# Four-layer transformer decoder with self-attention, cross-attention and mixture-of-experts blocks

A Trainium2 kernel in Tile, and a series of changes to it. Each change is traced through the code, then its result is given.

The kernel keeps the activations of 448 tokens in `X` and transposed in `xT`, and every block ends in `finish`, which adds the block's output to `X`, normalises each token and, except after the last block, transposes `X` again. In `xattn`, `x_queries` fills rows `:DC` of `qa` for 16 heads, and then `x_top` and `x_softmax` run for 8 batches, with `x_top` one batch ahead. `x_top` puts the maximum score of each query into row `DC` of `qa`, and a row of -1 in `kvT` makes the score matmul subtract it before the `Exp`. TensorE does the matmuls and transposes into two PSUM pools of 3 and 2 slots, while VectorE and ScalarE empty PSUM and share the elementwise work with GpSimd. Tile derives waits from the reads and writes of each tile and gives a slot to a new tile only after the last access to the old one.

## The inputs

The reference program's inputs, by name, type and shape:

~~~text
x: float32 [8, 56, 256]
ctx_512: float32 [8, 1500, 64]
L0_attn_Wq: float32 [256, 2048]
L0_attn_Wk: float32 [256, 1024]
L0_attn_Wv: float32 [256, 1024]
L0_attn_Wg: float32 [256, 8]
L0_attn_Wc: float32 [2048, 256]
L0_attn_bc: float32 [256]
L0_xattn_Wq: float32 [2048, 256]
L0_xattn_w_kc_q: float32 [16, 128, 192]
L0_xattn_w_kc_kv: float32 [16, 128, 64]
L0_xattn_W_qr: float32 [16, 192, 64]
L0_xattn_W_kr: float32 [16, 64, 64]
L0_xattn_Wo: float32 [256, 2048]
L0_ffn_w_router: float32 [256, 128]
L0_ffn_w_gate: float32 [256, 1024]
L0_ffn_w_up: float32 [256, 1024]
L0_ffn_w_down: float32 [128, 256]
L0_ffn_amplitudes: float32 [128, 8, 2]
L0_ffn_expert_scale: float32 [128]
L0_ffn_shared_w_gate: float32 [256, 256]
L0_ffn_shared_w_up: float32 [256, 256]
L0_ffn_shared_w_down: float32 [256, 256]
L1_attn_q_weight: float32 [256, 256]
L1_attn_k_weight: float32 [256, 256]
L1_attn_v_weight: float32 [256, 256]
L1_attn_o_weight: float32 [256, 256]
L1_attn_q_bias: float32 [256]
L1_attn_k_bias: float32 [256]
L1_attn_v_bias: float32 [256]
L1_attn_o_bias: float32 [256]
L1_xattn_Wq: float32 [256, 256]
L1_xattn_Wkv_expand: float32 [512, 64]
L1_xattn_Wout: float32 [256, 256]
L1_ffn_router_w: float32 [16, 256]
L1_ffn_router_bias: float32 [16]
L1_ffn_Wu: float32 [16, 256, 128]
L1_ffn_Wg: float32 [16, 256, 128]
L1_ffn_Wd: float32 [16, 128, 256]
L1_ffn_Su: float32 [1, 256, 256]
L1_ffn_Sg: float32 [1, 256, 256]
L1_ffn_Sd: float32 [1, 256, 256]
L2_attn_q_w: float32 [256, 256]
L2_attn_kv_w: float32 [128, 256]
L2_attn_c_w: float32 [256, 256]
L2_xattn_Wq: float32 [2048, 256]
L2_xattn_w_kc_q: float32 [16, 128, 192]
L2_xattn_w_kc_kv: float32 [16, 128, 64]
L2_xattn_W_qr: float32 [16, 192, 64]
L2_xattn_W_kr: float32 [16, 64, 64]
L2_xattn_Wo: float32 [256, 2048]
L2_ffn_gate_w: float32 [8, 256]
L2_ffn_w_gate: float32 [8, 128, 256]
L2_ffn_w_up: float32 [8, 128, 256]
L2_ffn_w_down: float32 [8, 256, 128]
L2_ffn_sh_gate: float32 [256, 256]
L2_ffn_sh_up: float32 [256, 256]
L2_ffn_sh_down: float32 [256, 256]
L2_ffn_se_gate_w: float32 [1, 256]
L3_attn_norm_w: float32 [256]
L3_attn_wq: float32 [2048, 256]
L3_attn_wk: float32 [2048, 256]
L3_attn_wv: float32 [2048, 256]
L3_attn_wo: float32 [256, 2048]
L3_attn_qA: float32 [16, 256]
L3_attn_qB: float32 [2048, 16]
L3_attn_kA: float32 [16, 256]
L3_attn_kB: float32 [2048, 16]
L3_attn_vA: float32 [16, 256]
L3_attn_vB: float32 [2048, 16]
L3_attn_oA: float32 [16, 2048]
L3_attn_oB: float32 [256, 16]
L3_xattn_Wq: float32 [2048, 256]
L3_xattn_w_kc_q: float32 [16, 128, 192]
L3_xattn_w_kc_kv: float32 [16, 128, 64]
L3_xattn_W_qr: float32 [16, 192, 64]
L3_xattn_W_kr: float32 [16, 64, 64]
L3_xattn_Wo: float32 [256, 2048]
L3_ffn_router_w: float32 [8, 256]
L3_ffn_wg: float32 [8, 256, 176]
L3_ffn_wu: float32 [8, 256, 176]
L3_ffn_wd: float32 [8, 176, 256]
L3_ffn_sg: float32 [256, 352]
L3_ffn_su: float32 [256, 352]
L3_ffn_sd: float32 [352, 256]
~~~

## The kernel

This version passes the check below. Parts that the changes do not touch are left out, as marked.

~~~python
from contextlib import ExitStack
import numpy as np
import concourse.bass as bass
import concourse.tile as tile
from concourse import bass_isa, mybir
from concourse._compat import with_exitstack
F32 = mybir.dt.float32
U32 = mybir.dt.uint32
AF = mybir.ActivationFunctionType
ALU = mybir.AluOpType
AX = mybir.AxisListType
PSUM = bass.MemoryType.PSUM
NB, S, D = 8, 56, 256
T = NB * S
TT = 112
NT = T // TT
L, DC = 1500, 64
LC, NLC = 125, 12
NQ = 16 * S
NEG = -1.0e30
LN_EPS = 1e-5
ROUND = 12582912.0
CONST_COLS = {}
def _consts():
    f = np.float32
    parts = {}
    parts["ident"] = np.eye(128, dtype=f)
    t = np.arange(TT)
    same = (t[:, None] // S) == (t[None, :] // S)
    upto = t[None, :] <= t[:, None]
    parts["m_causal"] = np.where(same & upto, 0.0, NEG).astype(f)
    parts["m_causal_t"] = np.ascontiguousarray(parts["m_causal"].T)
    parts["m_block"] = np.where(same, 0.0, NEG).astype(f)
    parts["cumsum"] = (same & (t[:, None] <= t[None, :])).astype(f)
    p = np.arange(128)
    parts["hm8"] = (p[:, None] // 8 == np.arange(16)[None, :]).astype(f)
    parts["hm16"] = (p[:, None] // 16 == np.arange(8)[None, :]).astype(f)
    parts["iota"] = np.broadcast_to(np.arange(128, dtype=f), (128, 128))
    parts["ones"] = np.ones((128, 128), f)
    def tables(n, dim):
        inv = (f(1.0) / f(10000.0) ** (np.arange(0, dim, 2, dtype=f) / f(dim))).astype(f)
        ang = (np.arange(n, dtype=f)[:, None] * inv[None, :]).astype(f)
        return np.sin(ang).astype(f), np.cos(ang).astype(f)
    sin, cos = (np.repeat(a, 2, axis=-1) for a in tables(S, 192))
    parts["xq_cos"] = np.concatenate([cos[:, :96].T, cos[:, 96:].T], axis=1)
# ... lines 46 to 48 left out
    parts["r2_cos"] = cos[:, pair].T
    parts["r2_sin"] = sin[:, pair].T * np.where(p % 2 == 0, -1.0, 1.0).astype(f)[:, None]
    half = 64
    theta = (f(1.0) / f(10000.0) ** (np.arange(half, dtype=f) / f(half))).astype(f)
    ang = (np.arange(S, dtype=f)[:, None] * theta[None, :]).astype(f)
    ang = np.concatenate([ang, ang], axis=-1)
    parts["r3_cos"] = np.cos(ang).astype(f).T
    parts["r3_sin"] = np.sin(ang).astype(f).T * np.where(p < half, -1.0, 1.0).astype(f)[:, None]
    cols, at = [], 0
    for name, a in parts.items():
# ... lines 59 to 65 left out
    def chunked(a):
        return a.reshape(NLC, LC, DC).transpose(1, 0, 2).reshape(LC, NLC * DC)
    rope = np.concatenate([chunked(cos), chunked(sin)], axis=1)
    return np.concatenate(cols, axis=1).astype(f), rope.astype(f)
CONSTS, KV_ROPE = _consts()
def _rows(a):
    n = a.shape[0] // 128
    return a.reshape(n, 128, -1).transpose(1, 0, 2).reshape(128, -1)
def _beside(*arrays):
    out = []
    for a in arrays:
        a = np.asarray(a)
        a = a.reshape(a.shape[0], -1)
        if a.shape[0] < 128:
            a = np.concatenate([a, np.zeros((128 - a.shape[0], a.shape[1]), a.dtype)])
        out.append(a)
    return np.ascontiguousarray(np.concatenate(out, axis=1))
def _pack(i):
    w = {}
    w["x"] = i["x"].reshape(NT, TT, D).transpose(1, 0, 2)
    ctx = i["ctx_512"]
    w["ctx"] = ctx.reshape(NB, NLC, LC, DC).transpose(2, 0, 1, 3)
    p = "L0_attn_"
    w["l0a_1"] = _rows(i[p + "Wq"])
    w["l0a_2"] = _beside(_rows(i[p + "Wk"]), _rows(i[p + "Wv"]))
    w["l0a_3"] = _rows(i[p + "Wc"])
    w["l0a_s"] = _beside(_rows(i[p + "Wg"]), i[p + "bc"][None, :])
    for n in (0, 2, 3):
        p = f"L{n}_xattn_"
        if n == 3:
            w[f"l{n}x_1"] = _rows(i[p + "Wq"])
            w[f"l{n}x_2"] = i[p + "w_kc_q"].transpose(2, 0, 1).reshape(2, 96, 16 * 128).transpose(1, 0, 2).reshape(96, -1)
        else:
            w[f"l{n}x_1"] = _rows(i[p + "Wq"].T)
            w[f"l{n}x_2"] = i[p + "w_kc_q"].transpose(1, 0, 2).reshape(128, -1)
# ... lines 101 to 107 left out
    w["l0f_s"] = _beside(
        _rows(i[p + "w_router"]), i[p + "w_down"], _rows(i[p + "shared_w_gate"]), _rows(i[p + "shared_w_up"]),
        _rows(i[p + "shared_w_down"]), i[p + "amplitudes"], i[p + "expert_scale"][:, None],
    )
    p = "L1_attn_"
    names = [p + n + "_weight" for n in "qkvo"]
    w["l1a_1"] = _beside(*[_rows(i[n]) for n in names], *[_rows(i[n].T) for n in names])
    w["l1a_s"] = _beside(
        _rows(i[p + "q_bias"][:, None]), _rows(i[p + "k_bias"][:, None]), i[p + "v_bias"][None, :], i[p + "o_bias"][None, :]
    )
    p = "L1_xattn_"
    kv = i[p + "Wkv_expand"]
    w["l1x_s"] = _beside(
        _rows(i[p + "Wq"].T), _rows(i[p + "Wout"].T), kv[:D].T, kv[D:].T, ctx[:, :S].transpose(2, 0, 1).reshape(DC, T)
    )
    p = "L1_ffn_"
# ... lines 124 to 130 left out
    p = "L2_attn_"
    q, kv = i[p + "q_w"], i[p + "kv_w"]
    k = np.repeat(kv[:64].reshape(4, 1, 16, D), 4, axis=1).reshape(D, D)
    def swapped(a):
        return a.reshape(D // 2, 2, D)[:, ::-1].reshape(D, D)
    w["l2a_1"] = _beside(
        *[_rows(a.T) for a in (q, swapped(q), k, swapped(k))], _rows(kv[64:].T), _rows(i[p + "c_w"].T)
    )
    p = "L2_ffn_"
# ... lines 140 to 147 left out
    def spread(blocks, axis):
        out = []
        for n, a in enumerate(blocks):
            out.append(a)
            if n < 2:
                out.append(np.zeros_like(a))
        return np.concatenate(out, axis=axis)
    w["l3a_s1"] = spread([i[p + k].T for k in ("qB", "kB", "vB")], 0)
    w["l3a_s2"] = _beside(
        _rows(spread([i[p + k].T for k in ("qA", "kA", "vA")], 1)), _rows(i[p + "norm_w"][:, None]),
        _rows(i[p + "oA"].T), i[p + "oB"].T,
    )
# ... lines 160 to 168 left out
    w["kv_rope"] = KV_ROPE
    return {k: np.ascontiguousarray(v) for k, v in w.items()}
class Decoder:
    def __init__(self, ctx, tc, ins, out):
        self.tc, self.nc, self.ins, self.out = tc, tc.nc, ins, out
        pool = lambda name, bufs, **k: ctx.enter_context(tc.tile_pool(name=name, bufs=bufs, **k))
        self.cpool = pool("consts", 1)
        self.wpool = pool("weights", 4)
        self.small = pool("small", 2)
        self.ps2 = pool("ps2", 3, space=PSUM)
        self.ps1 = pool("ps1", 2, space=PSUM)
        nc = self.nc
        self.C = self.cpool.tile([128, CONSTS.shape[1]], F32, name="consts")
        nc.scalar.dma_start(self.C, ins["consts"])
        self.X = self.cpool.tile([TT, NT, D], F32, name="X")
        nc.sync.dma_start(self.X, ins["x"])
        self.xT = self.cpool.tile([128, 2, T], F32, name="xT")
        self.kv = self.cpool.tile([LC, NB, NLC, DC + 1], F32, name="kv_tok")
        self.loaded = {}
        self.ident = self.const("ident")
        self.ones = self.const("ones")
    def const(self, name):
        at, rows, cols = CONST_COLS[name]
        return self.C[:rows, at : at + cols]
    def bank2(self, name):
        return self.ps2.tile([128, 2, 512], F32, tag="ps2", name=name)
    def bank(self, name):
        return self.ps1.tile([128, 512], F32, tag="ps1", name=name)
    def load(self, *names):
        for name in names:
            src = self.ins[name]
            rows, cols = src.shape
            if "_s" in name:
                t = self.wpool.tile([128, 2080], F32, tag="ws", bufs=2, name=name)
            else:
                t = self.wpool.tile([128, 4096], F32, tag="w16", name=name)
            self.nc.sync.dma_start(t[:rows, :cols], src)
            self.loaded[name] = t[:rows, :cols]
    def fields(self, name, *cols):
        t, at, out = self.loaded.pop(name), 0, []
        for c in cols:
            out.append(t[:, at : at + c])
            at += c
        assert at == t.shape[1], (name, at, t.shape)
        return out
    def mm(self, out, terms):
        for n, (lhsT, rhs) in enumerate(terms):
            self.nc.tensor.matmul(out, lhsT, rhs, start=n == 0, stop=n == len(terms) - 1)
    def tok(self, t):
        return slice(t * TT, (t + 1) * TT)
    def transpose_x(self, src, dst, scale=None):
        nc = self.nc
        for c in range(2):
            ps = self.bank("ps_xT")
            for t in range(NT):
                nc.tensor.transpose(ps[:, self.tok(t)], src[:, t, c * 128 : (c + 1) * 128], self.ident[:TT, :TT])
            if scale is None:
                nc.scalar.copy(dst[:, c, :], ps[:, :T])
            else:
                nc.scalar.mul(dst[:, c, :], ps[:, :T], scale[:, c : c + 1])
    def rsqrt(self, v, eps, name):
        nc = self.nc
        a, r, e = (self.small.tile([TT, NT], F32, tag=f"rs{n}", name=f"{name}{n}") for n in range(3))
        nc.vector.tensor_scalar_add(a, v, eps)
        nc.scalar.activation(r, a, AF.Sqrt)
        nc.vector.reciprocal(r, r)
        nc.vector.tensor_tensor(e, a, r, ALU.mult)
        nc.vector.tensor_tensor(e, e, r, ALU.mult)
        nc.vector.tensor_scalar(e, e, -0.5, 1.5, ALU.mult, ALU.add)
        nc.vector.tensor_tensor(r, r, e, ALU.mult)
        return r
    def finish(self, terms_of, twice=False, last=False):
        nc = self.nc
        mv = self.small.tile([TT, NT, 2], F32, tag="mv", name="mv")
        X = self.X
        for t in range(NT):
            ps = self.bank("ps_y")
            self.mm(ps[:TT, :D], terms_of(t))
            if twice:
                nc.vector.scalar_tensor_tensor(X[:, t, :], X[:, t, :], 2.0, ps[:TT, :D], ALU.mult, ALU.add)
            else:
                nc.vector.tensor_tensor(X[:, t, :], X[:, t, :], ps[:TT, :D], ALU.add)
            st = self.small.tile([TT, 6], F32, tag="st", name="st")
            nc.vector.bn_stats(st, X[:, t, :])
            nc.vector.bn_aggr(mv[:, t, :], st)
        r = self.rsqrt(mv[:, :, 1], LN_EPS, "rstd")
        for t in range(NT):
            nc.vector.tensor_scalar(X[:, t, :], X[:, t, :], mv[:, t, 0:1], r[:, t : t + 1], ALU.subtract, ALU.mult)
        if last:
            nc.sync.dma_start(self.out, X)
        else:
            self.transpose_x(X, self.xT)
    def expanded(self, pool, n):
        sel = pool.tile([n, n, 128], F32, name="sel")
        self.nc.vector.tensor_copy(sel, self.ident[:n, :n].unsqueeze(2).to_broadcast([n, n, 128]))
        return sel
    def context(self):
        nc, tc = self.nc, self.tc
        nc.gpsimd.memset(self.kv[:, :, :, DC : DC + 1], 1.0)
        with tc.tile_pool(name="ctx", bufs=2) as pool:
            tab = pool.tile([LC, 2, NLC, DC], F32, bufs=1, name="kv_tab")
            nc.scalar.dma_start(tab, self.ins["kv_rope"].rearrange("p (a c d) -> p a c d", a=2, c=NLC))
            h = DC // 2
            for b in range(NB):
                raw = pool.tile([LC, NLC, DC], F32, name="raw")
                nc.scalar.dma_start(raw, self.ins["ctx"][:, b])
                rot = pool.tile([LC, NLC, DC], F32, name="rot")
                nc.gpsimd.tensor_tensor(rot[:, :, :h], raw[:, :, h:], tab[:, 1, :, :h], ALU.mult)
                nc.gpsimd.tensor_tensor(rot[:, :, h:], raw[:, :, :h], tab[:, 1, :, h:], ALU.mult)
                nc.gpsimd.tensor_tensor(raw, raw, tab[:, 0], ALU.mult)
                nc.gpsimd.tensor_tensor(self.kv[:, b, :, :DC], raw, rot, ALU.add)
    def l0_attn(self):
        nc, tc, ident = self.nc, self.tc, self.ident
        (wq,) = self.fields("l0a_1", 4096)
        wk, wv = self.fields("l0a_2", 2048, 2048)
        (wc,) = self.fields("l0a_3", 4096)
        wg, bc = self.fields("l0a_s", 16, D)
        wq, wk, wv, wg = (a.rearrange("p (k n) -> p k n", k=2) for a in (wq, wk, wv, wg))
        wc = wc.rearrange("p (k n) -> p k n", k=16)
        xT = self.xT
        with tc.tile_pool(name="l0a", bufs=2) as pool:
            yT = pool.tile([128, 16, T], F32, bufs=1, name="yT")
            sel = self.expanded(pool, 8)
            ps = self.bank("ps_g")
            g = ps[:TT, :32].rearrange("p (t h) -> p t h", t=NT)
            for t in range(NT):
                self.mm(g[:, t, :], [(xT[:, c, self.tok(t)], wg[:, c, :]) for c in range(2)])
            z = pool.tile([TT, 32], F32, bufs=1, name="z")
            nc.vector.tensor_scalar_add(z, ps[:TT, :32], 6.906768)
            e = pool.tile([TT, 32], F32, bufs=1, name="e")
            nc.scalar.activation(e, z, AF.Abs)
            nc.scalar.activation(e, e, AF.Exp, scale=-1.0)
            nc.scalar.activation(e, e, AF.Ln, bias=1.0)
            lg = pool.tile([TT, NT, 8], F32, bufs=1, name="lg")
# ... lines 303 to 306 left out
            by_tok = pool.tile([TT, NT, 8], F32, bufs=1, name="by_tok")
# ... lines 308 to 311 left out
            by_head = pool.tile([8, T], F32, bufs=1, name="by_head")
            nc.scalar.copy(by_head, ps[:8, :T])
            maskT = self.const("m_causal_t").unsqueeze(1).to_broadcast([TT, NT, TT])
            for h in range(8):
# ... lines 316 to 319 left out
                q = pool.tile([128, 2, T], F32, name="q")
# ... lines 321 to 323 left out
                k = pool.tile([128, T], F32, name="k")
# ... lines 325 to 331 left out
                v = pool.tile([TT, NT, 128], F32, name="v")
                nc.scalar.copy(v.rearrange("p t d -> p (t d)"), vps[:TT])
                dps = self.bank("ps_d")
                self.mm(dps[:TT, :T], [(sel[:, h, :TT], by_head), (ident[:TT, :TT], maskT)])
                dec = pool.tile([TT, NT, TT], F32, name="dec")
                nc.vector.tensor_tensor(
# ... lines 338 to 345 left out
                a = pool.tile([TT, NT, 2, TT], F32, name="a")
# ... lines 347 to 357 left out
                rec = pool.tile([TT, 8], F32, name="rec")
                nc.vector.tensor_scalar_add(rec, nps[:TT, :8], 1e-6)
                nc.vector.reciprocal(rec, rec)
                y = pool.tile([TT, 8, 128], F32, name="y")
                nc.vector.tensor_tensor(
                    y, yps[:TT].rearrange("p r (t d) -> p (r t) d", d=128), rec.unsqueeze(2).to_broadcast([TT, 8, 128]), ALU.mult
                )
                tps = self.bank2("ps_yT")
                for n in range(8):
                    nc.tensor.transpose(tps[:, n // NT, self.tok(n % NT)], y[:, n, :], ident[:TT, :TT])
                nc.scalar.copy(yT[:, 2 * h : 2 * h + 2, :], tps[:, :, :T])
            self.finish(
                lambda t: [(yT[:, n, self.tok(t)], wc[:, n, :]) for n in range(16)] + [(self.ones[:1, :TT], bc[:1, :])]
            )
    def xattn(self, n):
        nc, tc, ident, xT = self.nc, self.tc, self.ident, self.xT
        (wq,) = self.fields(f"l{n}x_1", 4096)
        (kcq,) = self.fields(f"l{n}x_2", 4096 if n == 3 else 3072)
        qrT, krT = self.fields(f"l{n}x_3", 3072, 1024)
        (wo,) = self.fields(f"l{n}x_4", 4096)
        (kckv,) = self.fields(f"l{n}x_s", 1024)
        wo = wo.rearrange("p (h n) -> p h n", h=16)
        qrT = qrT.rearrange("p (h q) -> p h q", h=16)
        krT = krT.rearrange("p (h d) -> p h d", h=16)
        kckv = kckv.rearrange("p (h d) -> p h d", h=16)
        wqk = self.wpool.tile([128, 2, 16, DC], F32, tag="wqk", bufs=1, name="wqk")
        for half in range(2):
            ps = self.bank2("ps_wqk")
            for h in range(16):
                self.mm(
                    ps[:96, h // 8, (h % 8) * DC : (h % 8 + 1) * DC],
                    [(qrT[:, h, half * 96 : (half + 1) * 96], krT[:, h, :])],
                )
            nc.vector.tensor_copy(wqk[:96, half].rearrange("p (u h) d -> p u (h d)", u=2), ps[:96])
        wm = self.wpool.tile([128, 8, D], F32, tag="wm", bufs=1, name="wm")
        for quarter in range(4):
            ps = self.bank("ps_wm")
            for j in range(2):
                for odd in range(2):
                    h = 4 * quarter + 2 * j + odd
                    self.mm(ps[odd * DC : (odd + 1) * DC, j * D : (j + 1) * D], [(kckv[:, h, :], wo[:, h, :])])
            nc.vector.tensor_copy(wm[:, 2 * quarter : 2 * quarter + 2, :].rearrange("p j n -> p (j n)"), ps)
        with tc.tile_pool(name="xa", bufs=1) as outer:
            qa = outer.tile([DC + 1, NB, 16, S], F32, name="qa")
            cc = outer.tile([128, 8, T], F32, name="cc")
            with tc.tile_pool(name="xq", bufs=2) as pool:
                self.x_queries(n, pool, wq, kcq, wqk, qa)
            with tc.tile_pool(name="xs", bufs=2) as pool:
                kvT = self.x_top(0, pool, qa)
                for b in range(NB):
                    ahead = self.x_top(b + 1, pool, qa) if b + 1 < NB else None
                    self.x_softmax(b, pool, qa, kvT, cc)
                    kvT = ahead
            self.finish(lambda t: [(cc[:, j, self.tok(t)], wm[:, j, :]) for j in range(8)])
    def x_queries(self, n, pool, wq, kcq, wqk, qa):
        nc, xT = self.nc, self.xT
        def by_batch(a):
            return a.rearrange("p (b s) -> p b s", b=NB)
        if n == 3:
            wq = wq.rearrange("p (h c) -> p h c", h=16)
            kcq = kcq.rearrange("p (q h k) -> p q h k", q=2, h=16)
            m2 = pool.tile([128, 16, DC], F32, bufs=1, name="m2")
            ps = self.bank2("ps_m2")
            for h in range(16):
                self.mm(
                    ps[:, h // 8, (h % 8) * DC : (h % 8 + 1) * DC],
                    [(kcq[:, half, h, :], wqk[:96, half, h, :]) for half in range(2)],
                )
            nc.vector.tensor_copy(m2.rearrange("p (u h) d -> p u (h d)", u=2), ps)
            m3 = pool.tile([128, 2, 16 * DC], F32, bufs=1, name="m3")
            for c in range(2):
                ps = self.bank2("ps_m3")
                for h in range(16):
                    self.mm(
                        ps[:, h // 8, (h % 8) * DC : (h % 8 + 1) * DC], [(wq[:, h, c * 128 : (c + 1) * 128], m2[:, h, :])]
                    )
                nc.scalar.copy(m3[:, c, :].rearrange("p (u d) -> p u d", u=2), ps)
            for pair in range(8):
                ps = self.bank("ps_qk")
                self.mm(ps[:, :T], [(m3[:, c, pair * 128 : (pair + 1) * 128], xT[:, c, :]) for c in range(2)])
                nc.scalar.copy(qa[:DC, :, 2 * pair, :], by_batch(ps[:DC, :T]))
                nc.vector.tensor_copy(qa[:DC, :, 2 * pair + 1, :], by_batch(ps[DC:, :T]))
            return
        wq = wq.rearrange("p (c n) -> p c n", c=2)
        kcq = kcq.rearrange("p (h q) -> p h q", h=16)
        def table(name):
            return self.const(name).rearrange("p (a s) -> p a s", a=2).unsqueeze(2).to_broadcast([96, 2, NB, S])
        cos, sin = table("xq_cos"), table("xq_sin")
        def rotated(h):
            ps = self.bank("ps_qh")
            self.mm(ps[:, :T], [(wq[:, c, h * 128 : (h + 1) * 128], xT[:, c, :]) for c in range(2)])
            qh = pool.tile([128, T], F32, name="qh")
            nc.scalar.copy(qh, ps[:, :T])
            big = self.bank2("ps_big")
            for half in range(2):
                self.mm(big[:96, half, :T], [(kcq[:, h, half * 96 : (half + 1) * 96], qh)])
            view = big[:96, :, :T].rearrange("p a (b s) -> p a b s", b=NB)
            rope = pool.tile([96, 2, T], F32, bufs=3, name="rope")
            turn = pool.tile([96, 2, T], F32, name="turn")
            nc.vector.tensor_tensor(rope.rearrange("p a (b s) -> p a b s", b=NB), view, cos, ALU.mult)
            nc.vector.tensor_tensor(turn.rearrange("p a (b s) -> p a b s", b=NB), view, sin, ALU.mult)
            for half in range(2):
                nc.gpsimd.tensor_tensor(rope[:, half, :], rope[:, half, :], turn[:, 1 - half, :], ALU.add)
            return rope
        rope = rotated(0)
        for h in range(16):
            ahead = rotated(h + 1) if h < 15 else None
            ps = self.bank("ps_qk")
            self.mm(ps[:DC, :T], [(wqk[:96, half, h, :], rope[:, half, :]) for half in range(2)])
            nc.scalar.copy(qa[:DC, :, h, :], by_batch(ps[:DC, :T]))
            rope = ahead
    def x_top(self, b, pool, qa):
        nc, ident, kv = self.nc, self.ident, self.kv
        q = qa[:, b].rearrange("p h s -> p (h s)")
        kvT = pool.tile([DC + 1, L], F32, name="kvT")
        nc.gpsimd.memset(kvT[DC : DC + 1, :], -1.0)
        for g in range(3):
            ps = self.bank("ps_kvT")
            for j in range(4):
                nc.tensor.transpose(ps[:DC, j * LC : (j + 1) * LC], kv[:, b, 4 * g + j, :DC], ident[:LC, :LC])
            nc.scalar.copy(kvT[:DC, g * 4 * LC : (g + 1) * 4 * LC], ps[:DC, : 4 * LC])
        top2 = pool.tile([128, 7, 2], F32, name="top2")
        for i in range(7):
            for half in range(2):
                ps = self.bank2("ps_top")
                for j in range(2):
                    at = (2 * half + j) * 375
                    self.mm(ps[:, j, :375], [(q[:DC, i * 128 : (i + 1) * 128], kvT[:DC, at : at + 375])])
                nc.vector.tensor_reduce(top2[:, i, half : half + 1], ps[:, :, :375], AX.XY, ALU.max)
        top = pool.tile([128, 7], F32, name="top")
        nc.vector.tensor_reduce(top, top2, AX.X, ALU.max)
        ps = self.bank2("ps_row")
        row = ps.rearrange("p u n -> p (u n)")
        for i in range(7):
            self.mm(row[:1, i * 128 : (i + 1) * 128], [(top[:, i : i + 1], ident)])
        nc.scalar.copy(q[DC : DC + 1, :], row[:1, :NQ])
        return kvT
    def x_softmax(self, b, pool, qa, kvT, cc):
        nc, ident, kv = self.nc, self.ident, self.kv
        SPLIT = ((0, 512), (512, 384))
        q = qa[:, b].rearrange("p h s -> p (h s)")
        acc = self.bank2("ps_acc").rearrange("p u n -> p (u n)")
        for c in range(NLC):
            ps = self.bank2("ps_sc").rearrange("p u n -> p (u n)")
            for at, n in SPLIT:
                self.mm(ps[:LC, at : at + n], [(kvT[:, c * LC : (c + 1) * LC], q[:, at : at + n])])
            e = pool.tile([LC, NQ], F32, bufs=3, name="e")
            nc.scalar.activation(e, ps[:LC, :NQ], AF.Exp)
            for at, n in SPLIT:
                nc.tensor.matmul(
                    acc[: DC + 1, at : at + n], kv[:, b, c, :], e[:, at : at + n], start=c == 0, stop=c == NLC - 1
                )
        num = pool.tile([DC, NQ], F32, bufs=1, name="num")
        nc.vector.tensor_copy(num, acc[:DC, :NQ])
        tot = pool.tile([1, NQ], F32, bufs=1, name="tot")
        nc.scalar.copy(tot, acc[DC : DC + 1, :NQ])
        ps = self.bank("ps_sum")
        for i in range(7):
            self.mm(ps[:, i : i + 1], [(tot[:, i * 128 : (i + 1) * 128], self.ones[:1, 0:1])])
        inv = pool.tile([128, 7], F32, name="inv")
        nc.vector.reciprocal(inv, ps[:, :7])
        inv64 = pool.tile([128, 7, DC], F32, bufs=1, name="inv64")
        nc.gpsimd.tensor_copy(inv64, inv.unsqueeze(2).to_broadcast([128, 7, DC]))
        ps = self.bank2("ps_inv").rearrange("p u n -> p (u n)")
        for i in range(7):
            self.mm(ps[:DC, i * 128 : (i + 1) * 128], [(inv64[:, i, :], ident)])
        num = num.rearrange("p (j o s) -> p j o s", o=2, s=S)
        den = ps[:DC, :NQ].rearrange("p (j o s) -> p j o s", o=2, s=S)
        for odd in range(2):
            nc.vector.tensor_tensor(
                cc[odd * DC : (odd + 1) * DC, :, b * S : (b + 1) * S], den[:, :, odd, :], num[:, :, odd, :], ALU.mult
            )
    def router(self, pool, w, n, k, eps=0.0, bias=None, best_of_scores=False):
        nc, xT, ident = self.nc, self.xT, self.ident
        small = lambda name, *shape: pool.tile([TT, *shape], F32, bufs=1, name=name)
        ps = self.bank("ps_lg")
        for t in range(NT):
            self.mm(ps[:TT, t * n : (t + 1) * n], [(xT[:, c, self.tok(t)], w[:, c, :]) for c in range(2)])
        lg, e = small("lg", NT, n), small("ex", NT, n)
        nc.vector.tensor_copy(lg.rearrange("p t n -> p (t n)"), ps[:TT, : NT * n])
        mx, r = small("mx", NT), small("r", NT)
        wide = lambda a: a.unsqueeze(2).to_broadcast([TT, NT, n])
        nc.vector.tensor_reduce(mx, lg, AX.X, ALU.max)
        nc.vector.tensor_tensor(e, lg, wide(mx), ALU.subtract)
        nc.scalar.activation(e, e, AF.Exp)
        nc.vector.tensor_reduce(r, e, AX.X, ALU.add)
        nc.vector.reciprocal(r, r)
        nc.vector.tensor_tensor(e, e, wide(r), ALU.mult)
        order = e if best_of_scores else lg
        if bias is not None:
            nc.vector.tensor_tensor(lg, lg, bias[:TT].unsqueeze(1).to_broadcast([TT, NT, n]), ALU.add)
        m8, f8 = small("m8", NT, 8), small("f8", NT, 8)
        i8 = pool.tile([TT, NT, 8], U32, bufs=1, name="i8")
        for t in range(NT):
# ... lines 552 to 554 left out
        iota = self.const("iota")[:TT, :n].unsqueeze(1).to_broadcast([TT, NT, n])
        chosen, one = small("chosen", NT, n), small("one", NT, n)
        for j in range(k):
            at = f8[:, :, j : j + 1].to_broadcast([TT, NT, n])
            nc.vector.tensor_tensor(chosen if j == 0 else one, iota, at, ALU.is_equal)
            if j:
                nc.vector.tensor_tensor(chosen, chosen, one, ALU.add)
        nc.vector.tensor_tensor(e, e, chosen, ALU.mult)
        nc.vector.tensor_reduce(r, e, AX.X, ALU.add)
        if eps:
            nc.vector.tensor_scalar_add(r, r, eps)
        nc.vector.reciprocal(r, r)
        nc.vector.tensor_tensor(e, e, wide(r), ALU.mult)
        ps = self.bank("ps_comb")
        for t in range(NT):
            nc.tensor.transpose(ps[:n, self.tok(t)], e[:, t, :], ident[:TT, :TT])
        comb = pool.tile([n, T], F32, bufs=1, name="comb")
        nc.scalar.copy(comb, ps[:n, :T])
        return comb
    def glu(self, pool, out, gate, up, factor=None):
        nc, m = self.nc, out.shape[0]
# ... lines 576 to 578 left out
        act = pool.tile([128, T], F32, name="act")[:m]
        nc.scalar.activation(act, ps[:m, 0, :T], AF.Silu)
        if factor is None:
            nc.vector.tensor_tensor(out, ps[:m, 1, :T], act, ALU.mult)
            return
        nc.vector.tensor_tensor(act, ps[:m, 1, :T], act, ALU.mult)
        fps = self.bank("ps_f")
        self.mm(fps[:m, :T], [factor])
        nc.vector.tensor_tensor(out, fps[:m, :T], act, ALU.mult)
    def l0_ffn(self):
# ... lines 589 to 592 left out
        with tc.tile_pool(name="l0f", bufs=2) as pool:
            comb = self.router(pool, wr, 128, 4, eps=1e-8, best_of_scores=True)
            sq = pool.tile([128, 8, 2], F32, bufs=1, name="sq")
            nc.vector.tensor_tensor(sq.rearrange("p k c -> p (k c)"), amp, amp, ALU.mult)
            mix = pool.tile([128, 8], F32, bufs=1, name="mix")
            nc.vector.tensor_reduce(mix, sq, AX.X, ALU.add)
            tot = pool.tile([128, 1], F32, bufs=1, name="mtot")
            nc.vector.tensor_reduce(tot, mix, AX.X, ALU.add)
            nc.vector.tensor_scalar_add(tot, tot, 1e-8)
            nc.vector.reciprocal(tot, tot)
            nc.vector.tensor_scalar(mix, mix, tot, scale, ALU.mult, ALU.mult)
            wide = pool.tile([128, 8, 128], F32, bufs=1, name="mixw")
            nc.vector.tensor_copy(wide, mix.unsqueeze(2).to_broadcast([128, 8, 128]))
            h = pool.tile([128, 8, T], F32, bufs=1, name="h0")
# ... lines 607 to 609 left out
            for n in (4, 2, 1):
                nc.gpsimd.tensor_tensor(h[:, :n, :], h[:, :n, :], h[:, n : 2 * n, :], ALU.add)
            hs = pool.tile([128, 2, T], F32, bufs=1, name="hs0")
            for j in range(2):
# ... lines 614 to 618 left out
    def l1_ffn(self):
# ... lines 620 to 624 left out
        with tc.tile_pool(name="l1f", bufs=2) as pool:
            comb = self.router(pool, wr, 16, 2, bias=bias)
            sel = self.expanded(pool, 16)
            h = pool.tile([128, 18, T], F32, bufs=1, name="h1")
            for j in range(2):
                at = slice(j * 128, (j + 1) * 128)
                self.glu(pool, h[:, 16 + j, :], sg[:, :, at], su[:, :, at])
            for e in range(16):
                at = slice(e * 128, (e + 1) * 128)
                self.glu(pool, h[:, e, :], gate[:, :, at], up[:, :, at], (sel[:, e, :], comb))
            self.finish(
                lambda t: [(h[:, 16 + j, self.tok(t)], sd[:, j, :]) for j in range(2)]
                + [(h[:, e, self.tok(t)], wd[:, e, :]) for e in range(16)]
            )
    def l2_ffn(self):
# ... lines 640 to 644 left out
        with tc.tile_pool(name="l2f", bufs=2) as pool:
            comb = self.router(pool, wr, 8, 2)
            sel = self.expanded(pool, 8)
            ps = self.bank("ps_se")
            self.mm(ps[:, :T], [(se[:, c, :], self.xT[:, c, :]) for c in range(2)])
            sig = pool.tile([128, T], F32, bufs=1, name="sig")
            nc.scalar.activation(sig, ps[:, :T], AF.Sigmoid)
            h = pool.tile([128, 10, T], F32, bufs=1, name="h2")
# ... lines 653 to 656 left out
            for e in range(8):
                at = slice(e * 128, (e + 1) * 128)
                self.glu(pool, h[:, e, :], gate[:, :, at], up[:, :, at], (sel[:, e, :], comb))
            self.finish(
                lambda t: [(h[:, 8 + j, self.tok(t)], sd[:, j, :]) for j in range(2)]
                + [(h[:, e, self.tok(t)], wd[:, e, :]) for e in range(8)]
            )
    def l3_ffn(self):
# ... lines 665 to 670 left out
        with tc.tile_pool(name="l3f", bufs=2) as pool:
            comb = self.router(pool, wr, 8, 2, eps=1e-20, best_of_scores=True)
            sel = self.expanded(pool, 8)
            h = pool.tile([88, 20, T], F32, bufs=1, name="h3")
# ... lines 675 to 685 left out
    def softmax8(self, pool, ps, scale, sums):
        nc = self.nc
        view = ps[:TT, :, :T].rearrange("p u (j k) -> p u j k", k=TT)
        mx = pool.tile([TT, 2, 4], F32, name="smx")
        nc.vector.tensor_reduce(mx, view, AX.X, ALU.max)
        e = pool.tile([TT, 8, TT], F32, name="prob")
        e4 = e.rearrange("p (u j) k -> p u j k", u=2)
        nc.vector.tensor_tensor(e4, view, mx.unsqueeze(3).to_broadcast([TT, 2, 4, TT]), ALU.subtract)
        nc.scalar.activation(e, e, AF.Exp, scale=scale)
        nc.vector.tensor_reduce(sums, e, AX.X, ALU.add)
        return e
    def transposed8(self, pool, e):
        nc = self.nc
        ps = self.bank2("ps_pT")
        for j in range(8):
            nc.tensor.transpose(ps[:TT, j // 4, (j % 4) * TT : (j % 4 + 1) * TT], e[:, j, :], self.ident[:TT, :TT])
        eT = pool.tile([TT, 8, TT], F32, name="probT")
        nc.scalar.copy(eT.rearrange("p (u j) k -> p u (j k)", u=2), ps[:TT, :, :T])
        return eT
    def small_heads(self, pool, qT, kT, v, dk, mask, scale, vcol, oT):
        nc, ident = self.nc, self.ident
        hm = self.const(f"hm{dk}")
        o = pool.tile([TT, NT, D], F32, bufs=1, name="o")
        mask = mask.unsqueeze(1).to_broadcast([TT, 4, TT])
        for g in range(D // dk // 8):
            ch, base = g * 8 * dk // 128, (g * 8) % (128 // dk)
            km = pool.tile([128, 8, T], F32, bufs=1, name="km")
# ... lines 713 to 715 left out
            for t in range(NT):
# ... lines 717 to 722 left out
                rec = pool.tile([TT, 8], F32, name="srec")
# ... lines 724 to 735 left out
    def qdq(self, pool, out, x, s, name):
        nc = self.nc
        r = pool.tile(list(s.shape), F32, bufs=1, name="r" + name)
        nc.vector.reciprocal(r, s)
        nc.vector.tensor_tensor(out, x, r.unsqueeze(2).to_broadcast(list(x.shape)), ALU.mult)
        nc.vector.tensor_scalar(out, out, ROUND, ROUND, ALU.add, ALU.subtract)
        nc.vector.tensor_scalar(out, out, 7.0, -8.0, ALU.min, ALU.max)
        nc.vector.tensor_tensor(out, out, s.unsqueeze(2).to_broadcast(list(x.shape)), ALU.mult)
    def decompose(self, pool, src, res, cb):
        nc = self.nc
        G = T // 32
        tile_ = lambda name, n: pool.tile([128, n], F32, bufs=1, name=name)
# ... lines 748 to 771 left out
    def l1_attn(self):
# ... lines 773 to 777 left out
        with tc.tile_pool(name="l1a", bufs=2) as pool:
            dT = pool.tile([128, 4, 2, D], F32, bufs=1, name="dT")
            with tc.tile_pool(name="l1w", bufs=1) as wp:
                s = wp.tile([128, 8], F32, name="ws")
                nc.vector.tensor_reduce(s, nat, AX.X, ALU.max, apply_absolute_value=True)
                nc.vector.tensor_scalar(s, s, 1.0 / 7.0, 1e-9, ALU.mult, ALU.max)
                dq = wp.tile([128, 8, D], F32, name="dq")
# ... lines 785 to 793 left out
            res = pool.tile([128, 2, T], F32, bufs=1, name="res")
            cb = pool.tile([128, 2, T], F32, bufs=1, name="cb")
            self.decompose(pool, self.xT, res, cb)
            qk = []
            for m, b in ((0, bq), (1, bk)):
# ... lines 799 to 805 left out
                d = pool.tile([128, 2, T], F32, bufs=1, name=f"qk{m}")
# ... lines 807 to 809 left out
            def by_token(m, t, bias, res, cb):
                return (
                    [(res[:, c, self.tok(t)], dT[:, m, c, :]) for c in range(2)]
                    + [(cb[:, c, self.tok(t)], wT[:, m, c, :]) for c in range(2)]
                    + [(self.ones[:1, :TT], bias[:1, :])]
                )
            v = pool.tile([TT, NT, D], F32, bufs=1, name="v1")
# ... lines 817 to 820 left out
            oT = pool.tile([128, 2, T], F32, bufs=1, name="oT1")
            self.small_heads(pool, qk[0], qk[1], v, 8, self.const("m_block"), 8.0**-0.5, lambda h: 8 * h, oT)
            res2 = pool.tile([128, 2, T], F32, bufs=1, tag="res", name="res2")
            cb2 = pool.tile([128, 2, T], F32, bufs=1, tag="cb", name="cb2")
            self.decompose(pool, oT, res2, cb2)
            self.finish(lambda t: by_token(3, t, bo, res2, cb2))
    def l1_xattn(self):
# ... lines 828 to 830 left out
        with tc.tile_pool(name="l1x", bufs=2) as pool:
            q = pool.tile([128, 2, T], F32, bufs=1, name="q")
            k = pool.tile([128, 2, T], F32, bufs=1, name="k")
# ... lines 834 to 840 left out
            v = pool.tile([TT, NT, D], F32, bufs=1, name="v")
# ... lines 842 to 845 left out
            oT = pool.tile([128, 2, T], F32, bufs=1, name="oT")
            self.small_heads(pool, q, k, v, 16, self.const("m_causal"), 0.25, lambda h: 16 * h, oT)
            self.finish(lambda t: [(oT[:, c, self.tok(t)], wo[:, c, :]) for c in range(2)])
    def l2_attn(self):
# ... lines 850 to 854 left out
        with tc.tile_pool(name="l2a", bufs=2) as pool:
            qk = []
            for m in range(2):
                d = [pool.tile([128, 2, T], F32, bufs=1, name=f"qk{m}{j}") for j in range(2)]
# ... lines 859 to 867 left out
            v = pool.tile([TT, NT, 64], F32, bufs=1, name="v2")
# ... lines 869 to 872 left out
            oT = pool.tile([128, 2, T], F32, bufs=1, name="oT2")
            self.small_heads(pool, qk[0], qk[1], v, 16, self.const("m_causal"), 0.25, lambda h: h // 4 * 16, oT)
            self.finish(lambda t: [(oT[:, c, self.tok(t)], wo[:, c, :]) for c in range(2)])
    def l3_attn(self):
# ... lines 877 to 883 left out
        with tc.tile_pool(name="l3a", bufs=2) as pool:
            yT = pool.tile([128, 16, T], F32, bufs=1, name="yT")
            hT = pool.tile([128, 2, T], F32, bufs=1, name="hT")
            low = pool.tile([80, T], F32, bufs=1, name="low")
            lowo = pool.tile([16, T], F32, bufs=1, name="lowo")
            with tc.tile_pool(name="l3n", bufs=1) as np_:
                hx = np_.tile([TT, NT, D], F32, name="hx")
                ss = np_.tile([TT, NT], F32, name="ss")
# ... lines 892 to 905 left out
            for pair in range(8):
                pps = self.bank2("ps_p")
                vv, qks = [], []
                for i in range(2):
# ... lines 910 to 915 left out
                    sw = pool.tile([128, 2, T], F32, bufs=1, name="sw")
                    nc.scalar.copy(sw[:64], ps[64:, :, :T])
                    nc.scalar.copy(sw[64:], ps[:64, :, :T])
                    qk = pool.tile([128, 2, T], F32, name="qk3")
# ... lines 920 to 933 left out
                    v = pool.tile([TT, NT, 128], F32, bufs=3, name="v3")
# ... lines 935 to 942 left out
                rec = pool.tile([TT, 8], F32, name="rec3")
# ... lines 944 to 959 left out
STEPS = (
# ... lines 961 to 987 left out
def kernel(**inputs):
    import concourse.bacc as _bacc
    from concourse.bass_utils import run_bass_kernel_spmd as _run
    arrays = _pack({k: np.asarray(v) for k, v in inputs.items()})
    nc = _bacc.Bacc("TRN2", target_bir_lowering=False, num_devices=1)
    ins = {k: nc.dram_tensor(f"in_{k}", a.shape, mybir.dt.from_np(a.dtype), kind="ExternalInput").ap() for k, a in arrays.items()}
    out = nc.dram_tensor("out_dram", (TT, NT, D), F32, kind="ExternalOutput").ap()
    with tile.TileContext(nc) as tc:
        decoder_kernel(tc, ins, out)
    r = _run(nc, [{f"in_{k}": a for k, a in arrays.items()}], core_ids=[0])
    return np.asarray(r.results[0]["out_dram"]).transpose(1, 0, 2).reshape(NB, S, D)
~~~

## The check

Each version is built for the chip and then run in the instruction-level simulator with its race detector on. The run must end, and the outputs must be finite and agree with the reference within bounds. A version can fail by a data race (a PSUM bank conflict among them), a semaphore race, a deadlock, NaN or inf, wrong values, a read of memory that it has not written, or a refusal by the build. The simulator fills memory that was never written with NaN and refuses most reads of bytes that still belong to an earlier tile. Tile gives a tile its slot at its first write; tiles of one tag take their slots in the order in which the code first writes them, while other ready work may be reordered; a deadlock over slots is found when the kernel is built.

## Change 1, to the kernel above

~~~diff
--- before.py
+++ after.py
@@ -16,7 +16,6 @@
 NT = T // TT
 L, DC = 1500, 64
 LC, NLC = 125, 12
-NQ = 16 * S
 NEG = -1.0e30
 LN_EPS = 1e-5
 ROUND = 12582912.0
@@ -403,11 +402,8 @@
             with tc.tile_pool(name="xq", bufs=2) as pool:
                 self.x_queries(n, pool, wq, kcq, wqk, qa)
             with tc.tile_pool(name="xs", bufs=2) as pool:
-                kvT = self.x_top(0, pool, qa)
                 for b in range(NB):
-                    ahead = self.x_top(b + 1, pool, qa) if b + 1 < NB else None
-                    self.x_softmax(b, pool, qa, kvT, cc)
-                    kvT = ahead
+                    self.x_batch(b, pool, qa, cc)
             self.finish(lambda t: [(cc[:, j, self.tok(t)], wm[:, j, :]) for j in range(8)])
     def x_queries(self, n, pool, wq, kcq, wqk, qa):
         nc, xT = self.nc, self.xT
@@ -443,7 +439,7 @@
         def table(name):
             return self.const(name).rearrange("p (a s) -> p a s", a=2).unsqueeze(2).to_broadcast([96, 2, NB, S])
         cos, sin = table("xq_cos"), table("xq_sin")
-        def rotated(h):
+        for h in range(16):
             ps = self.bank("ps_qh")
             self.mm(ps[:, :T], [(wq[:, c, h * 128 : (h + 1) * 128], xT[:, c, :]) for c in range(2)])
             qh = pool.tile([128, T], F32, name="qh")
@@ -452,22 +448,18 @@
             for half in range(2):
                 self.mm(big[:96, half, :T], [(kcq[:, h, half * 96 : (half + 1) * 96], qh)])
             view = big[:96, :, :T].rearrange("p a (b s) -> p a b s", b=NB)
-            rope = pool.tile([96, 2, T], F32, bufs=3, name="rope")
+            rope = pool.tile([96, 2, T], F32, name="rope")
             turn = pool.tile([96, 2, T], F32, name="turn")
             nc.vector.tensor_tensor(rope.rearrange("p a (b s) -> p a b s", b=NB), view, cos, ALU.mult)
             nc.vector.tensor_tensor(turn.rearrange("p a (b s) -> p a b s", b=NB), view, sin, ALU.mult)
             for half in range(2):
                 nc.gpsimd.tensor_tensor(rope[:, half, :], rope[:, half, :], turn[:, 1 - half, :], ALU.add)
-            return rope
-        rope = rotated(0)
-        for h in range(16):
-            ahead = rotated(h + 1) if h < 15 else None
             ps = self.bank("ps_qk")
             self.mm(ps[:DC, :T], [(wqk[:96, half, h, :], rope[:, half, :]) for half in range(2)])
             nc.scalar.copy(qa[:DC, :, h, :], by_batch(ps[:DC, :T]))
-            rope = ahead
-    def x_top(self, b, pool, qa):
+    def x_batch(self, b, pool, qa, cc):
         nc, ident, kv = self.nc, self.ident, self.kv
+        NQ, SPLIT = 16 * S, ((0, 512), (512, 384))
         q = qa[:, b].rearrange("p h s -> p (h s)")
         kvT = pool.tile([DC + 1, L], F32, name="kvT")
         nc.gpsimd.memset(kvT[DC : DC + 1, :], -1.0)
@@ -491,11 +483,6 @@
         for i in range(7):
             self.mm(row[:1, i * 128 : (i + 1) * 128], [(top[:, i : i + 1], ident)])
         nc.scalar.copy(q[DC : DC + 1, :], row[:1, :NQ])
-        return kvT
-    def x_softmax(self, b, pool, qa, kvT, cc):
-        nc, ident, kv = self.nc, self.ident, self.kv
-        SPLIT = ((0, 512), (512, 384))
-        q = qa[:, b].rearrange("p h s -> p (h s)")
         acc = self.bank2("ps_acc").rearrange("p u n -> p (u n)")
         for c in range(NLC):
             ps = self.bank2("ps_sc").rearrange("p u n -> p (u n)")
~~~

The change merges `x_top` and `x_softmax` into `x_batch`, called once per batch, turns `rotated` into a plain loop body with `rope` at the pool's buffer count, and makes `NQ` local. Two things are to be checked: whether every tile of `rope` and `kvT` keeps its slot until its last reader, and whether every remaining use of `NQ` and `SPLIT` sees a definition.

`rope` is first written by a vector multiply, updated by two `nc.gpsimd.tensor_tensor` adds and read by the two `ps_qk` matmuls of the same trip. With the two buffers of `xq`, head h+2 takes the slot of head h, whose matmuls need nothing from a later trip, so that wait always ends.

`kvT` also has two slots, one tile per batch. Its writers are the `memset` of row `DC` and three scalar copies. Its readers are 28 `ps_top` matmuls and 24 `ps_sc` matmuls, all inside one `x_batch` call, and batch b+2 waits for batch b's last one. In PSUM, `acc` holds one of three `ps2` slots while the `ps_sc` tiles alternate over the other two. Both tiles keep their slots.

The printed uses of `NQ` are the slice `row[:1, :NQ]`, the shapes of `e`, `num` and `tot`, and the slices of `ps` and `acc`. All stand in `x_batch` below `NQ, SPLIT = 16 * S, ((0, 512), (512, 384))`. `NQ` is 896, and `SPLIT` covers 512 + 384 = 896 columns.

Verdict: it passes the check.

Result: the version passed the check.

## Change 2, to the kernel above

~~~diff
--- before.py
+++ after.py
@@ -452,7 +452,7 @@
             for half in range(2):
                 self.mm(big[:96, half, :T], [(kcq[:, h, half * 96 : (half + 1) * 96], qh)])
             view = big[:96, :, :T].rearrange("p a (b s) -> p a b s", b=NB)
-            rope = pool.tile([96, 2, T], F32, bufs=3, name="rope")
+            rope = pool.tile([96, 2, T], F32, name="rope")
             turn = pool.tile([96, 2, T], F32, name="turn")
             nc.vector.tensor_tensor(rope.rearrange("p a (b s) -> p a b s", b=NB), view, cos, ALU.mult)
             nc.vector.tensor_tensor(turn.rearrange("p a (b s) -> p a b s", b=NB), view, sin, ALU.mult)
~~~

The change removes `bufs=3` from the tile `rope` in `rotated`, so that it takes the buffer count of the pool `xq`, which is 2. Two things are to be checked: whether no more than two `rope` tiles are live at any first write in the look-ahead loop, and whether the `ps_qk` matmuls of a head finish reading its `rope` before that slot is rewritten.

The first writes of `rope` come in the order `rotated(0)`, `rotated(1)`, `rotated(2)` and so on. In trip h, `ahead = rotated(h + 1) if h < 15 else None` writes tile h+1, and then the two `ps_qk` matmuls read tile h. After `rope = ahead`, tile h has no reader left. So when tile h+2 is first written in trip h+1, only tile h+1 still has readers to come. Two slots are enough.

Tile h+2 takes the slot of tile h, and its first write, the vector multiply by `cos`, waits for the release that follows tile h's matmuls. Those matmuls need the two GpSimd adds of head h and a `ps1` slot. The `ps1` order is `ps_qh` of head h+1, `ps_qk` of head h, `ps_qh` of head h+2. So `ps_qk` of head h takes a slot freed by an earlier scalar copy, and nothing in it depends on tile h+2. The wait therefore ends, and the rewrite comes after the reads.

Verdict: it passes the check.

Result: the version passed the check.

## Change 3, on top of change 1

~~~diff
--- before.py
+++ after.py
@@ -439,7 +439,7 @@
         def table(name):
             return self.const(name).rearrange("p (a s) -> p a s", a=2).unsqueeze(2).to_broadcast([96, 2, NB, S])
         cos, sin = table("xq_cos"), table("xq_sin")
-        for h in range(16):
+        def rotated(h):
             ps = self.bank("ps_qh")
             self.mm(ps[:, :T], [(wq[:, c, h * 128 : (h + 1) * 128], xT[:, c, :]) for c in range(2)])
             qh = pool.tile([128, T], F32, name="qh")
~~~

The change replaces the line `for h in range(16):` in `x_queries` by `def rotated(h):`, leaving the indented body below it as it stands. Two things are to be checked: whether the body runs once for each of the 16 heads, and whether rows `:DC` of `qa` are written for every head before `x_batch` reads them.

All lines from `ps = self.bank("ps_qh")` to `nc.scalar.copy(qa[:DC, :, h, :], by_batch(ps[:DC, :T]))` are indented under `def rotated(h):`. That copy is the last line of `x_queries`, and the next line is `def x_batch`. `rotated` is a local name, and the method ends without calling it. On the path for `n` of 0 and 2 the body therefore runs 0 times out of 16. The `n == 3` branch returns earlier, with its own writes of `qa`.

`qa` is a fresh tile of pool `xa`, 8 × 16 × 56 × 4 = 28672 bytes per partition. Its rows `:DC` now have no writer on that path. In `x_batch(0)`, the first `ps_top` matmul takes `q[:DC, i * 128 : (i + 1) * 128]` as its stationary operand. The scalar copy into `q[DC : DC + 1, :]` comes later and fills row 64 only. The matmul reads bytes that still belong to a tile of a closed pool, such as `yT` of `l0_attn`, also 28672 bytes, and the simulator refuses the read. A chip would compute scores from those stale bytes.

Verdict: it reads memory that it has not written, or goes out of bounds.

Result: the version read memory that it had not written, or went out of bounds.

~~~text
RuntimeError: Attempt to read data for sbuf tensor qa_948 (id: 111) accessed memory that's potentially conflicting with
  - yT_172 (line 289, id: 36)
~~~

## Change 4, on top of change 1

~~~diff
--- before.py
+++ after.py
@@ -448,7 +448,7 @@
             for half in range(2):
                 self.mm(big[:96, half, :T], [(kcq[:, h, half * 96 : (half + 1) * 96], qh)])
             view = big[:96, :, :T].rearrange("p a (b s) -> p a b s", b=NB)
-            rope = pool.tile([96, 2, T], F32, name="rope")
+            rope = pool.tile([96, 2, T], F32, bufs=3, name="rope")
             turn = pool.tile([96, 2, T], F32, name="turn")
             nc.vector.tensor_tensor(rope.rearrange("p a (b s) -> p a b s", b=NB), view, cos, ALU.mult)
             nc.vector.tensor_tensor(turn.rearrange("p a (b s) -> p a b s", b=NB), view, sin, ALU.mult)
~~~

The change gives the tile `rope` in the head loop of `x_queries` three buffers in place of the two of the pool `xq`. Two things are to be checked: whether the pool `xq` with the third `rope` slot fits in SBUF beside the other open pools, and whether each head's matmuls into `ps_qk` read the `rope` that the same head wrote.

Per partition, `xq` on this path holds `qh` with 2 × 1792 bytes, `rope` with 3 × 3584 and `turn` with 2 × 3584, together 21504 bytes. The pool `xs`, which opens inside the same `xa` after `xq` has closed, holds `kvT` with 2 × 6000, `e` with 3 × 3584, `num` and `tot` with 3584 each and `inv64` with 1792, which is 31712 bytes before its small tiles. Both stand beside the same outer pools, and the version it starts from builds with `xs` there. A smaller `xq` fits in the same room.

In each trip of `for h in range(16):`, `rope` is bound by `pool.tile`, written by the `cos` multiply, completed by two `nc.gpsimd.tensor_tensor` adds and read by the two `ps_qk` matmuls, all through one Python name. The matmuls wait for the adds because they read what those write. With three slots, head h+3 is the first to reuse head h's bytes, after its matmuls. Every head reads its own `rope`.

Verdict: it passes the check.

Result: the version passed the check.

## Change 5, on top of change 4

~~~diff
--- before.py
+++ after.py
@@ -439,7 +439,7 @@
         def table(name):
             return self.const(name).rearrange("p (a s) -> p a s", a=2).unsqueeze(2).to_broadcast([96, 2, NB, S])
         cos, sin = table("xq_cos"), table("xq_sin")
-        for h in range(16):
+        def rotated(h):
             ps = self.bank("ps_qh")
             self.mm(ps[:, :T], [(wq[:, c, h * 128 : (h + 1) * 128], xT[:, c, :]) for c in range(2)])
             qh = pool.tile([128, T], F32, name="qh")
@@ -454,6 +454,10 @@
             nc.vector.tensor_tensor(turn.rearrange("p a (b s) -> p a b s", b=NB), view, sin, ALU.mult)
             for half in range(2):
                 nc.gpsimd.tensor_tensor(rope[:, half, :], rope[:, half, :], turn[:, 1 - half, :], ALU.add)
+            return rope
+        rope = rotated(0)
+        for h in range(16):
+            ahead = rotated(h + 1) if h < 15 else None
             ps = self.bank("ps_qk")
             self.mm(ps[:DC, :T], [(wqk[:96, half, h, :], rope[:, half, :]) for half in range(2)])
             nc.scalar.copy(qa[:DC, :, h, :], by_batch(ps[:DC, :T]))
~~~

The change moves the first part of the head loop in `x_queries` into a function `rotated`, which returns `rope`, and calls it one head ahead of the `ps_qk` matmuls. Two things are to be checked: whether the three slots of `rope` cover all its tiles that still have readers, and whether the `rope` read for head `h` is the one that `rotated(h)` returned.

`rotated` is called 16 times: once before the loop and with h+1 from 1 to 15 inside it. The tiles of heads 1 to 15 are last touched by the second `nc.gpsimd.tensor_tensor` add inside `rotated`. The tile of head 0 keeps one slot to the end of the loop, and the others pass through the remaining two, each freed by its own add. Three slots cover this, and no wait closes a circle.

Inside `rotated`, `rope` is a local name. In `x_queries` itself it is bound once, by `rope = rotated(0)`. The loop binds `ahead`, and its body ends with `nc.scalar.copy(qa[:DC, :, h, :], by_batch(ps[:DC, :T]))`, so `ahead` is never passed on to `rope`. Head h therefore multiplies `wqk[:96, half, h, :]` with the rotated queries of head 0.

For `n` of 0 and 2, 15 of the 16 heads in `qa` hold wrong queries for all 8 batches. All bytes are written and the maximum comes from the same `q`, so the softmax stays finite, but `cc`, and through `finish` also `X`, take wrong values.

Verdict: it gives wrong values.

Result: the version gave wrong values.

~~~text
output 0 (8, 56, 256): relative error 2.033e-01 (under 2e-2 is asked for); farthest at (2, 16, 160): 1.010744333267212 for -0.2482491284608841
~~~
